# Gather index staging on the Pool queue: counts for the `idx_copied` semaphore and the order of the opening copies

A Trainium2 kernel in raw Bass, reviewed for correctness before it was run.

## The reference

~~~python
import numpy as np
import jax
import jax.numpy as jnp
def _softmax(x, axis=-1):
    return jax.nn.softmax(x, axis=axis)
def _gelu(x):
    return jax.nn.gelu(x, approximate=True)
def _silu(x):
    return jax.nn.silu(x)
def _sigmoid(x):
    return jax.nn.sigmoid(x)
def _layernorm(x, axis=-1, eps=1e-05):
    m = jnp.mean(x, axis=axis, keepdims=True)
    v = jnp.var(x, axis=axis, keepdims=True)
    return (x - m) / jnp.sqrt(v + eps)
def _scatter_add(tgt, idx, src, axis=0):
    return tgt.at[idx].add(src)
def _segment_sum(src, seg, n):
    return jax.ops.segment_sum(src, seg, n)
kernel_name = 'mk_cond_resid_d1_seqx_r2_324d77'
def setup_inputs(seed: int=0):
    np.random.seed(seed)
    _w = jnp.asarray
    def _rec_inputs():
        import jax
        import jax.numpy as jnp
        _rk = jax.random.key(seed)
        x = 7.22e-05 + 1 * jax.random.normal(jax.random.fold_in(_rk, 1), (16, 512, 1024), jnp.float32)
        _lenS = 512 - jax.random.randint(jax.random.fold_in(_rk, 7), (16,), 0, max(1, 512 // 4) + 1, jnp.int32)
        _lenS2 = 512 - jax.random.randint(jax.random.fold_in(_rk, 8), (16,), 0, max(1, 512 // 4) + 1, jnp.int32)
        cond_2048 = jax.random.bernoulli(jax.random.fold_in(_rk, 11), 0.5063, (16, 1024)).astype(jnp.float32)
        return (x, cond_2048)
    x, cond_2048 = _rec_inputs()
    def _L0_cond_setup():
        import jax, jax.numpy as jnp
        import numpy as np
        NH = 8
        NEG = -1e+30
        key = jax.random.key(seed)
        k1, k2, k3, k4 = jax.random.split(key, 4)
        B, D, T = (4, 512, 1024)
        x = jax.random.normal(k1, (B, D, T), dtype=jnp.float32)
        mask = jax.random.randint(k2, (B, T), 0, 2).astype(jnp.float32)
        lim = float(np.sqrt(6.0 / (D + D)))
        Wq = jax.random.uniform(k3, (D, D), dtype=jnp.float32, minval=-lim, maxval=lim)
        Wo = jax.random.uniform(k4, (D, D), dtype=jnp.float32, minval=-lim, maxval=lim)
        return {'x': x, 'mask': mask, 'Wq': Wq, 'Wo': Wo}
    _L0_cond_all = _L0_cond_setup()
    _L0_cond_in = {k: v for k, v in _L0_cond_all.items() if k in ('Wq', 'Wo')}
    del _L0_cond_all
    return {'x': x, 'cond_2048': cond_2048, 'L0_cond_Wq': _L0_cond_in['Wq'], 'L0_cond_Wo': _L0_cond_in['Wo']}
def reference(x, cond_2048, L0_cond_Wq, L0_cond_Wo):
    import jax
    import jax.numpy as jnp
    def _L0_cond_ref(x, mask, Wq, Wo):
        import jax, jax.numpy as jnp
        import numpy as np
        NH = 8
        NEG = -1e+30
        B, D, T = x.shape
        dk = D // NH
        scale = 1.0 / jnp.sqrt(jnp.asarray(dk, x.dtype))
        xt = jnp.transpose(x, (0, 2, 1))
        q = xt @ Wq.T
        qh = q.reshape(B, T, NH, dk).transpose(0, 2, 1, 3)
        scores = scale * jnp.einsum('bhqd,bhkd->bhqk', qh, qh)
        cmask = mask[:, None, None, :]
        rmask = mask[:, None, :, None]
        logits = (scores * cmask + (1.0 - cmask) * NEG) * rmask
        attn = jax.nn.softmax(logits, axis=-1)
        ctx = jnp.einsum('bhqk,bhkd->bhqd', attn, qh)
        ctx = ctx.transpose(0, 2, 1, 3).reshape(B, T, D)
        out = ctx @ Wo.T
        return jnp.transpose(out, (0, 2, 1))
    x = x + _L0_cond_ref(x, cond_2048, L0_cond_Wq, L0_cond_Wo)
    return x
_drawn_inputs = setup_inputs
def setup_inputs(seed=0):
    import zlib
    import numpy as np
    out = dict(_drawn_inputs(seed))
    spreads = {}
    factors = {}
    for name, (base, spread) in spreads.items():
        noise = np.random.default_rng([zlib.crc32(name.encode()), seed]).standard_normal(out[name].shape)
        drawn = base * np.exp(spread * noise) if base else spread * noise
        out[name] = jnp.asarray(drawn.astype(out[name].dtype))
    for name, factor in factors.items():
        out[name] = (out[name] * factor).astype(out[name].dtype)
    return out
~~~

## The kernel before

This version deadlocked:

~~~text
DeadlockException: Deadlock detected!
simulate(): machine quiescent with 12 timeline(s) still parked — deadlock:
  core 0 I-134: parked on SemWait { wait: SyncWait { sync_type: semaphore, id: 140, ant_name: Some("mrow_done"), wait_mode: sem_ge_imm, wait_value: Some(5), wait_reg: None }, receive_overhead_ns: 0 }
  core 0 I-21054: parked on SemWait { wait: SyncWait { sync_type: semaphore, id: 118, ant_name: Some("mx_ready"), wait_mode: sem_ge_imm, wait_value: Some(52), wait_reg: None }, receive_overhead_ns: 7 }
  core 0 I-21056: parked on DeviceAcquire { device: Engine { engine: DVE, component: WAIT_STAGE }, role: OTHER, parts: DeviceParts { mask: 65535, mode: 0 } }
  core 0 I-2329: parked on SemWait { wait: SyncWait { sync_type: semaphore, id: 154, ant_name: Some("idx_copied"), wait_mode: sem_ge_imm, wait_value: Some(8), wait_reg: None }, receive_overhead_ns: 8 }
  core 0 I-32340: parked on DeviceAcquire { device: Engine { engine: PE, component: WAIT_STAGE }, role: OTHER, parts: DeviceParts { mask: 65535, mode: 0 } }
  core 0 I-32340: parked on SemWait { wait: SyncWait { sync_type: semaphore, id: 128, ant_name: Some("exp_done"), wait_mode: sem_ge_imm, wait_value: Some(29), wait_reg: None }, receive_overhead_ns: 29 }
  core 0 I-32341: parked on DeviceAcquire { device: Engine { engine: PE, component: WAIT_STAGE }, role: OTHER, parts: DeviceParts { mask: 65535, mode: 0 } }
[cut]
~~~

Parts that the change does not touch are left out, as marked.

~~~python
from contextlib import ExitStack
import concourse.bass as bass
from concourse import mybir
P = 128
F32 = mybir.dt.float32
F32R = mybir.dt.float32r
BF16 = mybir.dt.bfloat16
F16 = mybir.dt.float16
I32 = mybir.dt.int32
ALU = mybir.AluOpType
ACT = mybir.ActivationFunctionType
AX = mybir.AxisListType
HEADS = 8
DK = 64
PAIRS = HEADS // 2
NEG = -1e30
SLOTS = 4
OPA, OPB, OPY, OPX = range(4)
class Form:
    def __init__(self, name, NT, R, T, NP, NA, split):
        self.name, self.NT, self.R, self.T = name, NT, R, T
        self.C = NT * R
        self.H = self.C // 2
        self.NTALL = -(-T // R)
        self.RL = T - R * (self.NTALL - 1)
        self.NTAIL = self.NTALL - NT
        self.NP, self.NA = NP, NA
        self.split = split
    def rows(self, k):
        return self.RL if k == self.NTALL - 1 else self.R
def misc_jobs(form, has_prev, has_next):
    NT = form.NT
# ... lines 33 to 57 left out
TWO_PARTS = ("proj", "out", "w")
LATE = ("proj", "out", "w", "mT")
# ... lines 60 to 62 left out
def pool_jobs(form, has_prev, has_next):
    NT, NTAIL = form.NT, form.NTAIL
# ... lines 65 to 67 left out
    gathers = [max(steps[steps.index(at) + 2], (1, 4)) for at in scatters]
    for i in range(NTAIL):
        table[0, i].append(("add_w", i))
        table[1, i].append(("scatter_tail", i))
# ... lines 72 to 74 left out
    if has_next:
        for i in range(NTAIL):
            table[4, i].append(("gather", NT + i))
        for i in range(NT):
# ... lines 79 to 139 left out
def attention_kernel(nc, x_rows, mask_t, wq, wqT, woT, out_rows, B, T, D):
    KD = D // P
    TT = T // P
    forms = [Form("small", 5, 108, T, 4, 2, True), Form("middle", 5, 116, T, 4, 2, True),
             Form("full", 8, 128, T, 2, 1, False)]
    SCALE = float(DK) ** -0.5
    with ExitStack() as ctx:
        def sb(name, shape, dt, stack=ctx):
            return stack.enter_context(nc.sbuf_tensor(name, shape, dt))
        def psum(name, shape, dt):
            return ctx.enter_context(nc.psum_tensor(name, shape, dt))
        def sem(name):
            return ctx.enter_context(nc.semaphore(name))
        ST = [psum(f"scores{i}", [P, 512], F32) for i in range(3)]
        MX = [psum(f"max_scores{i}", [P, 512], F32) for i in range(2)]
        CT = psum("ctx_psum", [P, 512], F32)
        MB = [psum(f"misc{i}", [P, 512], F32) for i in range(2)]
        G = sb("G", [P, KD, D], F32)
        ident = sb("ident", [P, P], F32)
        identR = sb("identR", [P, P], F32R)
        ones64 = sb("ones64", [P, DK], F32)
        tiny = sb("tiny", [P, 1], F32)
        meanT = sb("meanT", [P, P], F32)
        n_all = sb("n_all", [P, B], F32)
        n_max = sb("n_max", [P, 1], F32)
        n_max_i = sb("n_max_i", [P, 1], I32)
        pos = sb("pos", [P, TT, B], F32)
        tokid = sb("tokid", [P, TT, B], F32)
        sems = {n: sem(n) for n in (
            "loaded mask_loaded consts_made iotas_made consts_cast mask_cast counted pos_step pos_done g_made g_kept "
            "place_step onehots_made perm_made idx_made jidx_made ops_cleared").split()}
        loaded, mask_loaded, consts_made, iotas_made, consts_cast, mask_cast, counted, pos_step, pos_done, g_made, \
            g_kept, place_step, onehots_made, perm_made, idx_made, jidx_made, ops_cleared = sems.values()
        s_ready, mx_ready, pv_done = sem("s_ready"), sem("mx_ready"), sem("pv_done")
        xT_ready, xbar_ready, w_ready = sem("xT_ready"), sem("xbar_ready"), sem("w_ready")
        proj_ready, v_ready, mT_ready = sem("proj_ready"), sem("v_ready"), sem("mT_ready")
        l_ready, out_ready = sem("l_ready"), sem("out_ready")
        exp_done, xT_kept, hi_done, v_kept = sem("exp_done"), sem("xT_kept"), sem("hi_done"), sem("v_kept")
        xbar_kept, w_kept, ct_kept, q_kept = sem("xbar_kept"), sem("w_kept"), sem("ct_kept"), sem("q_kept")
        whi_done, ctx_hi_done = sem("whi_done"), sem("ctx_hi_done")
        mx_red, mcol_done, mrow_done, lo_done = sem("mx_red"), sem("mcol_done"), sem("mrow_done"), sem("lo_done")
        ctx_done, xv_done, xsum_step, mask_step = sem("ctx_done"), sem("xv_done"), sem("xsum_step"), sem("mask_step")
        out_step, out_done, rsum_done = sem("out_step"), sem("out_done"), sem("rsum_done")
        recip_step, xlo_done, ctx_lo_done = sem("recip_step"), sem("xlo_done"), sem("ctx_lo_done")
        wlo_done = sem("wlo_done")
        pacc_step, idx_copied, tail_added = sem("pacc_step"), sem("idx_copied"), sem("tail_added")
        sp_passed, pool_passed = sem("sp_passed"), sem("pool_passed")
        dup = [sem(f"dup{i}") for i in range(SLOTS)]
        mrow_put = [sem(f"mrow_put{i}") for i in range(2)]
        gathered = [sem(f"gathered{i}") for i in range(TT)]
        scattered = [sem(f"scattered{i}") for i in range(TT)]
        gathered_tail = sem("gathered_tail")
        scattered_tail = [sem(f"scattered_tail{i}") for i in range(2)]
        start = ExitStack()
        mask_f = sb("mask_f", [P, TT, B], F32, start)
        mask_b = sb("mask_b", [P, TT, B], BF16, start)
        tri = sb("tri", [P, P], BF16, start)
        ones_b = sb("ones_b", [P, P], BF16, start)
        cnt = sb("cnt", [P, TT, B], F32, start)
        behind = sb("behind", [P, TT, B], F32, start)
        tokid_i = sb("tokid_i", [P, TT, B], I32, start)
        start.close()
        tensors = [{} for _ in forms]
        for f, t in zip(forms, tensors):
            own = ExitStack()
            def keep(name, shape, dt, stack=own, t=t, f=f):
                t[name] = sb(f"{f.name}_{name}", shape, dt, stack)
            keep("xg", [P, 2, f.NTALL, D], F32)
            keep("xcT", [P, KD, f.C], F32R if f.split else F32)
            keep("idx", [P, B, f.NTALL], I32)
            keep("jidx", [P, f.NTALL], F32)
            keep("idx_cur", [P, 2, f.NTALL], I32)
            keep("valid", [P, 2, f.NT], F32)
            keep("inv", [P, 2, f.NT], F32)
            keep("kbias", [P, 2, f.NT], F32)
            tables = ExitStack()
            t["jh"] = sb(f"{f.name}_jh", [P, TT, B], F32, tables)
            t["jl"] = sb(f"{f.name}_jl", [P, TT, B], F32, tables)
            t["tileno"] = sb(f"{f.name}_tileno", [P, f.NTALL], F32, tables)
            t["tileno_i"] = sb(f"{f.name}_tileno_i", [P, f.NTALL], I32, tables)
            t["rowno"] = sb(f"{f.name}_rowno", [P, f.R], F32, tables)
            t["rowno_i"] = sb(f"{f.name}_rowno_i", [P, f.R], I32, tables)
            t["jidx_i"] = sb(f"{f.name}_jidx_i", [P, f.NTALL], I32, tables)
            t["boff_i"] = sb(f"{f.name}_boff_i", [P, B, f.NTALL], I32, tables)
            t["boff"] = sb(f"{f.name}_boff", [P, B, f.NTALL], F32, tables)
            t["hot_tile_f"] = sb(f"{f.name}_hot_tile_f", [P, TT, B, f.NTALL], F32, tables)
            t["hot_tile"] = sb(f"{f.name}_hot_tile", [P, TT, B, f.NTALL], F16, tables)
            t["hot_row"] = sb(f"{f.name}_hot_row", [P, TT, B, f.R], F16, tables)
            tables.close()
            keep("ops", [P, SLOTS, 4, f.C], F32R)
            keep("H", [P, 2, f.C], F32R)
            keep("L", [P, 2, f.C], F32R)
            if f.split:
                keep("Q", [P, 2, f.C], F32)
            keep("V", [P, 2, f.NT, P], F32)
            keep("Pt", [P, f.NP, 2, f.H], F32)
            keep("Pacc", [P, f.NA, 2, f.H], F32)
            keep("ctxraw", [P, f.H], F32)
            keep("rsum", [P, f.H], F32)
            keep("w", [P, 2, D], F32)
            keep("xbarT", [P, KD, P], F32)
            keep("xsum", [P, D], F32)
            keep("xv", [P, f.NA, D], F32)
            keep("mxp", [P, 2, f.NT, 2], F32)
            keep("mcol", [P, 2, f.NT], F32)
            keep("mrow", [f.NT, 2, f.R], F32R)
            if f.split:
                for name in ("wqT_hi", "wqT_lo", "woT_hi", "woT_lo"):
                    keep(name, [P, KD, D], F32R)
                keep("xcT_lo", [P, KD, f.C], F32R)
                keep("ctx", [P, f.C], F32)
                keep("ctxT", [P, KD + 1, f.C], F32R)
                keep("ctxT_lo", [P, KD + 1, f.C], F32R)
            else:
                over = ExitStack()
                sb("under_wq", [P, KD, f.C - D], F32, over)
                wq_sb = sb("wq_sb", [P, KD, D], F32, over)
                over.close()
                keep("ctxT", [P, KD, f.C], F32)
                wqT_sb = sb("wqT_sb", [P, KD, D], F32, own)
                woT_sb = sb("woT_sb", [P, KD, D], F32, own)
            own.close()
        block = ctx.enter_context(nc.Block())
        plans = [with_banks(f) for f in forms]
        def run_batches(eng, form, plan, batch, tail):
            front, first, mid, last, tail_plan = plan
            batch(0, 0, first, False, True)
            batch(1, 1, mid, True, True)
            with eng.Fori(2, B - 2, 2) as b:
                batch(b, 0, mid, True, True)
                batch(b + 1, 1, mid, True, True)
            batch(B - 2, 0, mid, True, True)
            batch(B - 1, 1, last, True, False)
            tail(tail_plan)
        def ctx_chunk(f, pair, par):
            return KD if f.split and pair == 0 and par == 1 else pair
        def fitting_form(eng, body):
            eng.wait_ge(pos_done, 2)
            n = eng.value_load(n_max_i[0:1, 0:1], min_val=0, max_val=T)
            with eng.If(n <= forms[0].C):
                body(forms[0], tensors[0], plans[0])
            with eng.Else():
                with eng.If(n <= forms[1].C):
                    body(forms[1], tensors[1], plans[1])
                with eng.Else():
                    body(forms[2], tensors[2], plans[2])
        @block.sync
        def _(sp):
            sp.dma_start(mask_f[:].rearrange("p t b -> p (t b)"), mask_t).then_inc(mask_loaded, 16)
            for dst, src in ((wq_sb, wq), (woT_sb, woT), (wqT_sb, wqT)):
                sp.dma_start(dst[:], src.rearrange("(k p) n -> p k n", p=P)).then_inc(loaded, 16)
            def body(f, t, plan):
                NT, R = f.NT, f.R
                def copy_operands(s, h):
                    slot, r0, stage = h % SLOTS, DK * (h % 2), (h // 2) % 2
                    hi = t["H"][r0:r0 + DK, stage, :]
                    lo = t["L"][r0:r0 + DK, stage, :]
                    wait_alone(sp, lo_done, s - h % 2 + 2, sp_passed)
                    wait_alone(sp, s_ready, 2 * NT * (s - SLOTS + 1), sp_passed)
                    for op, half, src in ((OPA, 0, hi), (OPA, 1, lo), (OPB, 0, hi), (OPB, 1, hi), (OPY, 0, hi),
                                          (OPX, 0, lo)):
                        sp.dma_start(t["ops"][DK * half:DK * half + DK, slot, op, :].bitcast(F32),
                                     src.bitcast(F32)).then_inc(dup[slot], 16)
                def put_max_row(s, h):
                    wait_alone(sp, mrow_done, s + 1, sp_passed)
                    sp.dma_start(t["ops"][DK:DK + 1, h % SLOTS, OPX, :].bitcast(F32).rearrange("o (k r) -> o k r", r=R),
                                 t["mrow"][:, h % 2, :].bitcast(F32)).then_inc(mrow_put[h % 2], 16)
                sp.wait_ge(ops_cleared, 3)
                copy_operands(0, 0)
                copy_operands(1, 1)
                copy_operands(2, 2)
                put_max_row(0, 0)
                def batch(b, par, table, has_prev, has_next):
                    for h in range(HEADS):
                        s = HEADS * b + h
                        if h < HEADS - 1 or has_next:
                            put_max_row(s + 1, h + 1)
                        if h < HEADS - 3 or has_next:
                            copy_operands(s + 3, h + 3)
                run_batches(sp, f, plan, batch, lambda tail: None)
            fitting_form(sp, body)
        @block.gpsimd
        def _(pool):
            nc.gpsimd.memset(ident[:], 0.0).then_inc(consts_made, 1)
            nc.gpsimd.memset(tri[:], 1.0).then_inc(consts_made, 1)
            nc.gpsimd.memset(ones_b[:], 1.0).then_inc(consts_made, 1)
            nc.gpsimd.memset(ones64[:], 1.0).then_inc(consts_made, 1)
            nc.gpsimd.memset(meanT[:], 1.0 / T).then_inc(consts_made, 1)
            nc.gpsimd.memset(tiny[:], 1e-30).then_inc(consts_made, 1)
            pool.wait_ge(consts_made, 6)
            nc.gpsimd.affine_select(out=ident[:], in_=ident[:], compare_op=ALU.not_equal, fill=1.0, base=0,
                                    pattern=[[-1, P]], channel_multiplier=1).then_inc(consts_made, 1)
            nc.gpsimd.affine_select(out=tri[:], in_=tri[:], compare_op=ALU.is_ge, fill=0.0, base=0,
                                    pattern=[[1, P]], channel_multiplier=-1).then_inc(consts_made, 1)
            nc.gpsimd.iota(tokid_i[:], pattern=[[P, TT], [0, B]], base=0, channel_multiplier=1).then_inc(iotas_made, 1)
            def body(f, t, plan):
                NT, R, NTALL, NTAIL = f.NT, f.R, f.NTALL, f.NTAIL
                nc.gpsimd.iota(t["tileno_i"][:], pattern=[[1, NTALL]], base=0, channel_multiplier=0).then_inc(iotas_made, 1)
                nc.gpsimd.iota(t["rowno_i"][:], pattern=[[1, R]], base=0, channel_multiplier=0).then_inc(iotas_made, 1)
                nc.gpsimd.iota(t["jidx_i"][:], pattern=[[R, NTALL]], base=0, channel_multiplier=1).then_inc(iotas_made, 1)
                nc.gpsimd.iota(t["boff_i"][:], pattern=[[T, B], [0, NTALL]], base=0, channel_multiplier=0).then_inc(iotas_made, 1)
                def copy_order(b, par, k):
                    copies = NT + (1 if NTAIL else 0)
                    if k == NT:
                        at_least(pool, scattered_tail[par], 8 * NTAIL * (b - par))
                        nc.gpsimd.tensor_copy(t["idx_cur"][:R, par, NT:], t["idx"][:R, b, NT:]).then_inc(idx_copied, 1)
                        wait_alone(pool, idx_copied, copies * b + 1, pool_passed)
                    if k < NT:
                        at_least(pool, scattered[k], 16 * (b - 1))
                        nc.gpsimd.tensor_copy(t["idx_cur"][:R, par, k:k + 1],
                                              t["idx"][:R, b, k:k + 1]).then_inc(idx_copied, 1)
                        wait_alone(pool, idx_copied, copies * b + copies - NT + k + 1, pool_passed)
                def gather(b, par, k):
                    r = f.rows(k)
                    nc.gpsimd.indirect_dma_start(
                        out=t["xg"][:r, par, k, :], out_offset=None, in_=x_rows,
                        in_offset=bass.IndirectOffsetOnAxis(ap=t["idx_cur"][:r, par, k:k + 1], axis=0),
                    ).then_inc(gathered[k] if k < NT else gathered_tail, 16)
                def scatter(par, k, done):
                    r = f.rows(k)
                    nc.gpsimd.indirect_dma_start(
                        out=out_rows, in_=t["xg"][:r, par, k, :], in_offset=None,
                        out_offset=bass.IndirectOffsetOnAxis(ap=t["idx_cur"][:r, par, k:k + 1], axis=0),
                    ).then_inc(done, 16)
                def add_w(b, par, i):
                    if i == 0:
                        at_least(pool, w_kept, b + 1)
                        at_least(pool, xsum_step, (NTALL - 1) * (b + 1))
                    r, xk = f.rows(NT + i), t["xg"][:, par, NT + i, :]
                    nc.gpsimd.tensor_tensor(xk[:r], xk[:r], t["w"][:r, par, :], ALU.add).then_inc(tail_added, 1)
                def scatter_tail(b, par, i):
                    if i == 0:
                        wait_alone(pool, tail_added, NTAIL * (b + 1), pool_passed)
                    scatter(par, NT + i, scattered_tail[par])
                def job(name, arg, b, par):
                    if name == "scatter":
                        wait_alone(pool, out_done, NT * (b - 1) + arg + 1, pool_passed)
                        scatter(1 - par, arg, scattered[arg])
                    elif name == "gather":
                        if arg <= NT:
                            copy_order(b + 1, 1 - par, arg)
                        gather(b + 1, 1 - par, arg)
                    elif name == "add_w":
                        add_w(b, par, arg)
                    elif name == "scatter_tail":
                        scatter_tail(b, par, arg)
                def add_tile(s, h, k):
                    acc, p0 = t["Pacc"][:R, h % f.NA], (NT * h + k) % f.NP
                    if k == 1:
                        at_least(pool, l_ready, s - f.NA + 1)
                        other = t["Pt"][:R, (NT * h) % f.NP]
                    else:
                        pool.wait_ge(pacc_step, (NT - 1) * s + k - 1)
                        other = acc
                    pool.wait_ge(exp_done, 2 * (NT * s + k) + 2)
                    nc.gpsimd.tensor_tensor(acc, other, t["Pt"][:R, p0], ALU.add).then_inc(pacc_step, 1)
                pool.wait_ge(idx_made, 1)
                if NTAIL:
                    copy_order(0, 0, NT)
                for k in range(NTALL):
                    if k < NT:
                        copy_order(0, 0, k)
                    gather(0, 0, k)
                if f.split:
                    for i, (w, name) in enumerate(((wqT_sb, "wqT"), (woT_sb, "woT"))):
                        pool.wait_ge(whi_done, i + 1)
                        nc.gpsimd.tensor_tensor(t[name + "_lo"][:], w[:], t[name + "_hi"][:].bitcast(F32),
                                                ALU.subtract).then_inc(wlo_done, 1)
                pool.wait_ge(idx_made, 2)
                if f.split:
                    pool.wait_ge(wlo_done, 2)
                nc.gpsimd.memset(t["ops"][DK:P, :, OPX, :].bitcast(F32), 0.0).then_inc(ops_cleared, 1)
                nc.gpsimd.memset(t["ops"][DK:P, :, OPY, :].bitcast(F32), 0.0).then_inc(ops_cleared, 1)
                pool.wait_ge(ops_cleared, 2)
                nc.gpsimd.memset(t["ops"][DK:DK + 1, :, OPY, :].bitcast(F32), 1.0).then_inc(ops_cleared, 1)
                def batch(b, par, table, has_prev, has_next):
                    jobs = pool_jobs(f, has_prev, has_next)
                    for h in range(HEADS):
                        for k in range(NT):
                            if k > 0:
                                add_tile(HEADS * b + h, h, k)
                            for name, arg in jobs[h, k]:
                                job(name, arg, b, par)
                def tail(jobs):
                    for i in range(NT):
                        pool.wait_ge(out_done, NT * (B - 1) + i + 1)
                        scatter((B - 1) % 2, i, scattered[i])
                    for i in range(NT):
                        pool.wait_ge(scattered[i], 16 * B)
                    for par in range(2):
                        at_least(pool, scattered_tail[par], 8 * NTAIL * B)
                run_batches(pool, f, plan, batch, tail)
            fitting_form(pool, body)
        @block.scalar
        def _(act):
            act.wait_ge(consts_made, 8)
            def body(f, t, plan):
                NT, R, C, H = f.NT, f.R, f.C, f.H
                if f.split:
                    act.wait_ge(loaded, 48)
                    nc.scalar.copy(t["wqT_hi"][:], wqT_sb[:]).then_inc(whi_done, 1)
                    nc.scalar.copy(t["woT_hi"][:], woT_sb[:]).then_inc(whi_done, 1)
                for k in range(KD):
                    act.wait_ge(g_made, k + 1)
                    nc.scalar.copy(G[:, k, :], MB[k % 2][:, 0:D]).then_inc(g_kept, 1)
                def job(name, arg, bank, b, par):
                    if name == "xT":
                        act.wait_ge(xT_ready, NT * (b + 1) + arg + 1)
                        at_least(act, proj_ready, 2 * PAIRS * (b + 1))
                        nc.scalar.copy(t["xcT"][:, :, R * arg:R * arg + R],
                                       MB[bank][:, 0:KD * R].rearrange("p (c r) -> p c r", c=KD)).then_inc(xT_kept, 1)
                    elif name == "xbar":
                        act.wait_ge(xbar_ready, b + 2)
                        at_least(act, w_ready, b + 1)
                        nc.scalar.copy(t["xbarT"][:].rearrange("p k n -> p (k n)"), MB[bank][:, 0:KD * P]).then_inc(xbar_kept, 1)
                    elif name == "w":
                        act.wait_ge(w_ready, b + 2)
                        at_least(act, out_done, NT * b)
                        at_least(act, tail_added, f.NTAIL * b)
                        nc.scalar.copy(t["w"][:, 1 - par, :], MB[bank][:, 0:D]).then_inc(w_kept, 1)
                    elif name == "proj":
                        g, half = arg
                        p = PAIRS * b + g
                        act.wait_ge(proj_ready, 2 * p + half + 1)
                        at_least(act, lo_done, 2 * p - 2)
                        at_least(act, dup[(2 * g) % SLOTS], 96 * (2 * b + g // 2))
                        at_least(act, dup[(2 * g + 1) % SLOTS], 96 * (2 * b + g // 2))
                        at_least(act, v_ready, 2 * p - 2)
                        cols = slice(half * H, half * H + H)
                        q = MB[bank][:, 0:H]
                        if f.split:
                            nc.scalar.copy(t["Q"][:, g % 2, cols], q).then_inc(q_kept, 1)
                            act.wait_ge(q_kept, 2 * p + half + 1)
                            q = t["Q"][:, g % 2, cols]
                        nc.scalar.copy(t["H"][:, g % 2, cols], q).then_inc(hi_done, 1)
                    elif name == "V":
                        g, part = arg
                        p = PAIRS * b + g
                        n = min(4, NT - 4 * part)
                        act.wait_ge(v_ready, 2 * p + part + 1)
                        at_least(act, pv_done, NT * (2 * p - 2))
                        nc.scalar.copy(t["V"][:R, g % 2, 4 * part:4 * part + n, :],
                                       MB[bank][:R, 0:n * P].rearrange("r (k c) -> r k c", k=n)).then_inc(v_kept, 1)
                def keep_sums(s, bank):
                    act.wait_ge(l_ready, s + 1)
                    at_least(act, ctx_done, s)
                    nc.scalar.activation(t["rsum"][:], MB[bank][:, 0:H], ACT.Identity,
                                         bias=tiny[:, 0:1]).then_inc(rsum_done, 1)
                def keep_ctx(s, h):
                    act.wait_ge(pv_done, NT * (s + 1))
                    at_least(act, ctx_done, s)
                    nc.scalar.copy(t["ctxraw"][:], CT[:, 0:H]).then_inc(ct_kept, 1)
                def ctx_high(s, h, b, par):
                    act.wait_ge(ctx_done, s + 1)
                    at_least(act, out_ready, NT * (b - 1 if h < 2 else b))
                    pr = DK * (h % 2)
                    nc.scalar.copy(t["ctxT"][pr:pr + DK, ctx_chunk(f, h // 2, par), :],
                                   t["ctx"][pr:pr + DK, :]).then_inc(ctx_hi_done, 1)
                for name, arg, bank, before in plan[0]:
                    job(name, arg, bank, 0 if name in ("proj", "V") else -1, 1)
                def batch(b, par, table, has_prev, has_next):
                    for h in range(HEADS):
                        s = HEADS * b + h
                        for k in range(NT):
                            if k == 1 and (h > 0 or has_prev):
                                keep_ctx(s - 1, h - 1)
                            n = NT * s + k
                            if h == 0 and k == 0:
                                act.wait_ge(mask_step, 3 * (b + 1))
                            at_least(act, pv_done, n - f.NP + 1)
                            ko, so = k - f.NP, s
                            while ko < 0:
                                ko, so = ko + NT, so - 1
                            at_least(act, pacc_step, (NT - 1) * so + max(ko, 1))
                            for half in range(2):
                                act.wait_ge(s_ready, 2 * n + half + 1)
                                nc.scalar.activation(t["Pt"][:R, (NT * h + k) % f.NP, half, :],
                                                     ST[(2 * (NT * h + k) + half) % 3][:R, 0:H], ACT.Exp,
                                                     bias=t["kbias"][:R, par, k:k + 1],
                                                     scale=SCALE).then_inc(exp_done, 1)
                            for name, arg, bank, before in table[h, k]:
                                if name == "L":
                                    keep_sums(s - 1, bank)
                                else:
                                    job(name, arg, bank, b, par)
                            if f.split and k == 1 and h > 1:
                                ctx_high(s - 2, h - 2, b, par)
                            elif f.split and k == 1 and has_prev:
                                ctx_high(s - 2, HEADS + h - 2, b - 1, 1 - par)
                def tail(jobs):
                    keep_ctx(HEADS * B - 1, HEADS - 1)
                    keep_sums(HEADS * B - 1, jobs[0][2])
                    if f.split:
                        ctx_high(HEADS * B - 2, HEADS - 2, B - 1, (B - 1) % 2)
                        ctx_high(HEADS * B - 1, HEADS - 1, B - 1, (B - 1) % 2)
                run_batches(act, f, plan, batch, tail)
            fitting_form(act, body)
        @block.vector
        def _(dve):
            dve.wait_ge(mask_loaded, 16)
            nc.vector.tensor_copy(mask_b[:], mask_f[:]).then_inc(mask_cast, 1)
            dve.wait_ge(iotas_made, 1)
            nc.vector.tensor_copy(tokid[:], tokid_i[:]).then_inc(pos_step, 1)
            dve.wait_ge(consts_made, 8)
            nc.vector.tensor_copy(identR[:], ident[:]).then_inc(consts_cast, 1)
            dve.wait_ge(counted, 1)
            nc.vector.tensor_copy(cnt[:].rearrange("p t b -> p (t b)"), ST[0][:, 0:TT * B]).then_inc(pos_step, 1)
            nc.vector.tensor_copy(n_all[:], ST[1][:, 0:B]).then_inc(pos_step, 1)
            dve.wait_ge(pos_step, 3)
            nc.vector.tensor_tensor(behind[:], tokid[:], cnt[:], ALU.subtract).then_inc(pos_step, 1)
            nc.vector.tensor_reduce(n_max[:], n_all[:], AX.X, ALU.max).then_inc(pos_step, 1)
            dve.wait_ge(pos_step, 5)
            nc.vector.tensor_tensor(behind[:], behind[:], n_all[:].unsqueeze(1).to_broadcast([P, TT, B]),
                                    ALU.add).then_inc(pos_step, 1)
            nc.vector.tensor_copy(n_max_i[:], n_max[:]).then_inc(pos_done, 1)
            dve.wait_ge(pos_step, 6)
            nc.vector.scalar_tensor_tensor(out=cnt[:], in0=cnt[:], scalar=-1.0, in1=behind[:], op0=ALU.add,
                                           op1=ALU.subtract).then_inc(pos_step, 1)
            dve.wait_ge(pos_step, 7)
            nc.vector.tensor_tensor(cnt[:], cnt[:], mask_f[:], ALU.mult).then_inc(pos_step, 1)
            dve.wait_ge(pos_step, 8)
            nc.vector.tensor_tensor(pos[:], cnt[:], behind[:], ALU.add).then_inc(pos_done, 1)
            def body(f, t, plan):
                NT, R, C, H, NTALL = f.NT, f.R, f.C, f.H, f.NTALL
                chain = 0
                dve.wait_ge(iotas_made, 5)
                nc.vector.tensor_copy(t["tileno"][:], t["tileno_i"][:]).then_inc(place_step, 1)
                nc.vector.tensor_copy(t["rowno"][:], t["rowno_i"][:]).then_inc(place_step, 1)
                nc.vector.tensor_copy(t["jidx"][:], t["jidx_i"][:]).then_inc(jidx_made, 1)
                nc.vector.tensor_copy(t["boff"][:], t["boff_i"][:]).then_inc(place_step, 1)
                nc.vector.tensor_scalar(t["jh"][:], pos[:], float(R), None, ALU.is_ge).then_inc(place_step, 1)
                chain = 4
                for i in range(2, NTALL):
                    dve.wait_ge(place_step, chain)
                    nc.vector.scalar_tensor_tensor(out=t["jh"][:], in0=pos[:], scalar=float(R * i), in1=t["jh"][:],
                                                   op0=ALU.is_ge, op1=ALU.add).then_inc(place_step, 1)
                    chain += 1
                dve.wait_ge(place_step, chain)
                nc.vector.scalar_tensor_tensor(out=t["jl"][:], in0=t["jh"][:], scalar=-float(R), in1=pos[:],
                                               op0=ALU.mult, op1=ALU.add).then_inc(place_step, 1)
                hot_shape = [P, TT * B, NTALL]
                flat = lambda a: a[:].rearrange("p t b -> p (t b)").unsqueeze(2).to_broadcast(hot_shape)
                hot_f = t["hot_tile_f"][:].rearrange("p t b i -> p (t b) i")
                nc.vector.tensor_tensor(hot_f, t["tileno"][:].unsqueeze(1).to_broadcast(hot_shape), flat(t["jh"]),
                                        ALU.is_equal).then_inc(place_step, 1)
                chain += 2
                dve.wait_ge(place_step, chain)
                nc.vector.tensor_tensor(t["hot_tile"][:].rearrange("p t b i -> p (t b) i"), hot_f, flat(tokid),
                                        ALU.mult).then_inc(onehots_made, 1)
                nc.vector.tensor_tensor(t["hot_row"][:, :, 0], t["rowno"][:].unsqueeze(1).to_broadcast([P, TT, R]),
                                        t["jl"][:, :, 0].unsqueeze(2).to_broadcast([P, TT, R]),
                                        ALU.is_equal).then_inc(onehots_made, 1)
                for tt in range(TT):
                    nc.vector.tensor_tensor(t["hot_row"][:, tt, 1:], t["rowno"][:].unsqueeze(1).to_broadcast([P, B - 1, R]),
                                            t["jl"][:, tt, 1:].unsqueeze(2).to_broadcast([P, B - 1, R]),
                                            ALU.is_equal).then_inc(onehots_made, 1)
# ... lines 596 to 613 left out
                def sum_tokens(b, par, k):
# ... lines 615 to 623 left out
                    if k == NT:
                        at_least(dve, gathered_tail, 16 * f.NTAIL * (b + 1))
                    nc.vector.tensor_tensor(acc[:r], other, t["xg"][:r, par, k, :], ALU.add).then_inc(xsum_step, 1)
                def reduce_max(s, h, m):
# ... lines 628 to 766 left out
        def _(pe):
# ... lines 768 to 776 left out
            def body(f, t, plan):
                NT, R, C, H, NTALL = f.NT, f.R, f.C, f.H, f.NTALL
# ... lines 779 to 971 left out
def kernel(x, cond_2048, L0_cond_Wq, L0_cond_Wo):
# ... lines 973 to 976 left out
    B, D, T = x.shape
# ... lines 978 to 987 left out
    ins = [nc.dram_tensor(n, a.shape, F32, kind="ExternalInput").ap() for n, a in arrays.items()]
    out = nc.dram_tensor("out_rows", (B * T, D), F32, kind="ExternalOutput").ap()
# ... lines 990 to 993 left out
~~~

## The change

Each batch's row indices are copied from `idx` into the two-stage buffer `idx_cur` before indirect DMAs gather the rows. There is one copy per attended tile, and one copy for all the tail tiles together. The revision numbers the `idx_copied` waits in the order the batch schedule issues these copies: tiles 0 to NT-1, then the tail. The opening loop now uses that same order, so one formula serves batch 0 and every later batch.

~~~diff
--- before.py
+++ after.py
@@ -342,14 +342,14 @@
                     copies = NT + (1 if NTAIL else 0)
                     if k == NT:
                         at_least(pool, scattered_tail[par], 8 * NTAIL * (b - par))
                         nc.gpsimd.tensor_copy(t["idx_cur"][:R, par, NT:], t["idx"][:R, b, NT:]).then_inc(idx_copied, 1)
-                        wait_alone(pool, idx_copied, copies * b + 1, pool_passed)
+                        wait_alone(pool, idx_copied, copies * b + NT + 1, pool_passed)
                     if k < NT:
                         at_least(pool, scattered[k], 16 * (b - 1))
                         nc.gpsimd.tensor_copy(t["idx_cur"][:R, par, k:k + 1],
                                               t["idx"][:R, b, k:k + 1]).then_inc(idx_copied, 1)
-                        wait_alone(pool, idx_copied, copies * b + copies - NT + k + 1, pool_passed)
+                        wait_alone(pool, idx_copied, copies * b + k + 1, pool_passed)
                 def gather(b, par, k):
                     r = f.rows(k)
                     nc.gpsimd.indirect_dma_start(
                         out=t["xg"][:r, par, k, :], out_offset=None, in_=x_rows,
@@ -393,12 +393,10 @@
                         other = acc
                     pool.wait_ge(exp_done, 2 * (NT * s + k) + 2)
                     nc.gpsimd.tensor_tensor(acc, other, t["Pt"][:R, p0], ALU.add).then_inc(pacc_step, 1)
                 pool.wait_ge(idx_made, 1)
-                if NTAIL:
-                    copy_order(0, 0, NT)
                 for k in range(NTALL):
-                    if k < NT:
+                    if k <= NT:
                         copy_order(0, 0, k)
                     gather(0, 0, k)
                 if f.split:
                     for i, (w, name) in enumerate(((wqT_sb, "wqT"), (woT_sb, "woT"))):
~~~

## The check

The check is the build for the chip, then a run in the instruction-level simulator with its race detector on. The run must end, and the outputs must be finite and agree with the reference within bounds. The ways it can end:

A. it passes
B. a data race: two accesses to the same memory (SBUF, PSUM or DRAM) that nothing orders, a PSUM bank conflict among them
C. a semaphore race: a wait that different increments can meet, or an increment or clear that is not ordered with a wait and can change what the wait sees
D. deadlock or hang: instructions wait on each other for ever, whether the build finds the cycle, the simulator stops, or the run times out
E. NaN or inf turns up in an output or on the way
F. wrong values: finite, but they differ from the reference by more than the check allows
G. a read of memory that was never written or still holds another tile's data, or an access out of bounds
H. the build refuses the kernel: no space, an operand or instruction that the hardware rules do not allow, or a check of the builder such as low-precision accumulation
I. the chip stops the program with an error

## The review, before the run

**Cause of the old stop.** Pool was parked on `idx_copied >= 8`. With NT = 5 there are `copies = 6` per batch, and the old formula for b = 1, k = 0 gives 6 + 1 + 0 + 1 = 8. Batch 0 left the count at 6 and tile 0's copy made it 7. The wait therefore expected a tail copy that the schedule places later, at `table[4, i]`. The other parked engines follow from this. Act's exp for n = 14 needs `pacc_step >= 9`. Exp 13 passed with 8, so Pool was in the jobs of step (1,4) or (2,0), and gather 0 sits there.

**New counts, prologue.** With `if k <= NT`, the copies run k = 0..5 and the waits are 1..6. Each copy is waited for before the next. In the full form NTALL = NT = 8, so k never reaches NT, and the waits 1..8 are the same as before.

**New counts, steady state.** Batch b issues `copy_order(b + 1, 1 - par, arg)`. The base is 6(b+1), tiles wait for +1..+5 and the tail for +6. Six increments per batch match, through the Fori trips and batch B-2. The last batch has no gathers.

**Least trusted place.** The formula holds only if all five main gathers precede the tail gather at (4,0). `gathers` is each scatter plus two steps, at least (1,4), and the scatter list is not shown. On a tie at (4,0) the tail job is appended first, so its wait would need 6 with only 5 counted, and Pool would hang.
- The last scatter must therefore be at (3,2) or earlier.
- Gather 0 is at (1,4) or (2,0), so scatter 0 is at or before (1,3). At one tile per step the last gather is about (2,4). At one per two steps it is about (3,3). Both fit; one per three steps would not.
- `ctx_high` at (4,1) waits for every out of the previous batch, and only pair 0 has a second chunk. Output tiles should then finish within heads 1 to 3. This suspicion is narrowed rather than closed by a shown line.

**Reuse of `idx_cur`.** A main column is rewritten after `at_least(pool, scattered[k], 16 * (b - 1))`, which covers the last scatter that read it. The tail columns wait for `8 * NTAIL * (b - par)`, which is 16·NTAIL for each earlier batch of that parity. Both are right, and neither depends on the order that changed.

**Copy to DMA.** The `idx_copied` wait stands between the copy and the indirect DMA on the same queue. This is needed, because the Trainium skill's "GPSIMD Engine Reference" says program order does not make one Pool core's writes visible to another. Only one increment is outstanding at each wait, so different increments cannot satisfy it.

**Reuse of `xg`.** Gather b+1 overwrites batch b-1's stage. Main tiles are protected by `scattered[k]` and tail tiles by `scattered_tail`. `add_w` also waits for the whole `xsum_step` chain before changing a tail tile in place.

**DMA semaphores.** A second gather on `gathered[k]` is issued only after Pool has consumed exps of the batch that used the first. Two fills therefore do not mix. The waits are for full multiples of 16, as the skill's "DMA: Bandwidth & Descriptors" requires.

**Pool stalling on `out_done`.** If Pool blocks in the jobs of (1,3), its add for (1,3) is done and Act can run to n = 12, step (2,2). PE and Act have room to finish output tile 0, so no cycle is visible there.

**Indices and shapes.** Tiles hold 9·108 + 52 = 1024 rows (small) or 8·116 + 96 = 1024 rows (middle). The tail copy takes R rows of every tail column, and each DMA uses only `f.rows(k)`. Row ids should form a permutation, so scatters do not overlap.

**Numerics.** No arithmetic changes. Pool's code behind the parked wait was not reached by the previous run, so some risk remains in outputs and in the loop.

Chances: A 0.64, B 0.06, C 0.04, D 0.16, E 0.01, F 0.06, G 0.02, H 0.01, I 0.00.

Forecast: A

## The result

The version passed the check.

## Why

**What was wrong before.** The old dump shows an engine parked on `idx_copied` with `wait_value: Some(8)`. In the small and middle forms NT = 5 and `copies` = 6. The old tile formula gives 6 + 1 + 0 + 1 = 8 for b = 1, k = 0.

The old prologue made six copies, and tile 0 of batch 1 made the seventh. The eighth could only come from a later `idx_copied` copy. Every such copy is also on Pool and comes after this wait in Pool's own program, the tail copy at `table[4, i]` included. Pool was waiting for its own later instruction.

The full form does not fit the dump. There the old and new formulas are equal (8b + k + 1), and eight prologue copies would have met 8.

**How the others follow.** PE was parked on `exp_done` 29, the first half of n = 14. Act's exp for n = 14 needs `pacc_step` 9, whose ninth increment is Pool's add (2,1), behind the blocked gather. Act's own line does not appear before the cut, and the step that holds gather 0 is not printed, so this link is inferred from the code.

**Why the new numbers hold.** `copies * b + k + 1` and `copies * b + NT + 1` number the copies 1 to 6 within a batch. The prologue, with `if k <= NT`, issues them in that order. Later batches keep the base 6(b+1), with six increments per batch.

The tail wait asks for all six copies. If any main copy of the batch came after it, Pool would stop for ever. The run ended, so in the form it took, all five main gathers precede the tail gather. That closes the point the review could not close from the printed code.

**Copy before DMA.** The wait stands between the `tensor_copy` and the `indirect_dma_start`. Each copy is waited for before the next, so the count names exactly one copy.

**Reuse of `idx_cur` and `xg`.** Rewriting column k for batch b waits for `scattered[k]` at 16(b-1), meaning the scatters of batches 0 to b-2. The stage's last user is b-2. Tail columns wait for 8·NTAIL·(b-par), which is 16·NTAIL for each earlier batch of that parity. The change leaves these lines alone, and the race detector raised nothing.

**Slips that would have broken it (all not run).**
- New prologue with the old formula: tile 0 of batch 0 would wait for 2 with the count at 1, and hang.
- New formula with the old prologue: the first tail copy would wait for 6 with the count at 1, and hang.
- New order with the old tail wait, 6b + 1: the count is already 6b + 5, so the wait would pass at once and the tail gather would be unordered with its copy.

**What stays open.** The pass output does not say whether the small or the middle form ran. The other forms are not shown to have run. The bodies of `wait_alone` and `at_least` and the scatter placement are left out, so the exact margin between the last main gather and (4,0) is unknown.

## On a chip

Nothing shown ran on a chip. The Trainium skill's "GPSIMD Engine Reference" says that program order does not order the Pool cores against each other; here the `idx_copied` wait stands between each copy and the gather that reads its staged index. The pass also leaves open real timing, and the forms that the input did not select.

## The review in hindsight

The forecast was right. The deciding step was to rebuild the old stop from its number: 8 for b = 1, k = 0 against seven copies made. The review then recounted the new waits for the prologue and a steady batch. It also named a condition the new numbers need, that all five main gathers come before the tail gather at (4,0), and noted that the tail job is appended first on a tie. The passing run confirms that condition for the form that ran.

One small flaw: "Exp 13 passed with 8" is stated as a fact. The printed dump shows only the wait for `exp_done` 29, and Act's parked line is not printed. The count of 8 for exp 13 follows from `at_least(act, pacc_step, ...)`, but that exp 13 had passed is an inference and should have been marked as one.

## What to carry to other kernels

When a wait value is computed from an issue order, write out the order in the prologue and in the steady loop, and check that both match the formula. A value that is too high can make an engine wait for its own later instruction, as the deadlocked run shows. A value that is too low passes early and leaves the copy unordered, so a change of order has to change every formula that counts it. In a deadlock dump, solve the parked wait value for its loop indices first, because that can name the exact wait that is parked; then count the copies issued before it against the value.
